# First version of a raw-engine kernel for a residual graph convolution, a five-step gated graph network and two layer norms

A Trainium2 kernel in raw Bass, reviewed for correctness before it was run.

## The reference

~~~python
import numpy as np
import jax
import jax.numpy as jnp
def _softmax(x, axis=-1):
    return jax.nn.softmax(x, axis=axis)
def _gelu(x):
    return jax.nn.gelu(x, approximate=True)
def _silu(x):
    return jax.nn.silu(x)
def _sigmoid(x):
    return jax.nn.sigmoid(x)
def _layernorm(x, axis=-1, eps=1e-05):
    m = jnp.mean(x, axis=axis, keepdims=True)
    v = jnp.var(x, axis=axis, keepdims=True)
    return (x - m) / jnp.sqrt(v + eps)
def _scatter_add(tgt, idx, src, axis=0):
    return tgt.at[idx].add(src)
def _segment_sum(src, seg, n):
    return jax.ops.segment_sum(src, seg, n)
kernel_name = 'mk_adj_resnorm_d2_adj_r2_e33d61'
def setup_inputs(seed: int=0):
    np.random.seed(seed)
    _w = jnp.asarray
    def _rec_inputs():
        import jax
        import jax.numpy as jnp
        _gk = jax.random.key(seed)
        x = -0.0002928 + 1 * jax.random.normal(jax.random.fold_in(_gk, 1), (1354, 256), jnp.float32)
        _a = jax.random.bernoulli(jax.random.fold_in(_gk, 2), 0.00295421, (1354, 1354))
        adj = _a.astype(jnp.int32)
        return (x, adj)
    x, adj = _rec_inputs()
    def _L0_gnn_setup():
        import jax, jax.numpy as jnp
        import numpy as np
        N = 4096
        F_IN = 256
        F_OUT = 256
        key = jax.random.key(seed)
        k1, k2, k3 = jax.random.split(key, 3)
        X = jax.random.normal(k1, (N, F_IN), dtype=jnp.float32)
        adj = jax.random.randint(k2, (N, N), 0, 2, dtype=jnp.int32)
        limit = float(np.sqrt(6.0 / (F_IN + F_OUT)))
        weight = jax.random.uniform(k3, (F_IN, F_OUT), minval=-limit, maxval=limit, dtype=jnp.float32)
        return {'X': X, 'adj': adj, 'weight': weight}
    _L0_gnn_all = _L0_gnn_setup()
    _L0_gnn_in = {k: v for k, v in _L0_gnn_all.items() if k in ('weight',)}
    del _L0_gnn_all
    def _L1_gnn_setup():
        import jax, jax.numpy as jnp
        import numpy as np
        N = 2048
        STATE_DIM = 256
        OUTPUT_DIM = 256
        N_STEPS = 5
        W_STD = 0.02
        def _lin_params(key, out_dim, in_dim):
            W = jax.random.normal(key, (out_dim, in_dim), dtype=jnp.float32) * W_STD
            b = jnp.zeros((out_dim,), dtype=jnp.float32)
            return (W, b)
        key = jax.random.key(seed)
        ks = jax.random.split(key, 10)
        prop_state = jax.random.normal(ks[0], (N, STATE_DIM), dtype=jnp.float32)
        A = jax.random.randint(ks[1], (N, N), 0, 2, dtype=jnp.int64)
        in_W, in_b = _lin_params(ks[2], STATE_DIM, STATE_DIM)
        out_W, out_b = _lin_params(ks[3], STATE_DIM, STATE_DIM)
        r_W, r_b = _lin_params(ks[4], STATE_DIM, 3 * STATE_DIM)
        z_W, z_b = _lin_params(ks[5], STATE_DIM, 3 * STATE_DIM)
        h_W, h_b = _lin_params(ks[6], STATE_DIM, 3 * STATE_DIM)
        o1_W, o1_b = _lin_params(ks[7], STATE_DIM, STATE_DIM)
        o2_W, o2_b = _lin_params(ks[8], OUTPUT_DIM, STATE_DIM)
        return {'prop_state': prop_state, 'A': A, 'in_W': in_W, 'in_b': in_b, 'out_W': out_W, 'out_b': out_b, 'r_W': r_W, 'r_b': r_b, 'z_W': z_W, 'z_b': z_b, 'h_W': h_W, 'h_b': h_b, 'o1_W': o1_W, 'o1_b': o1_b, 'o2_W': o2_W, 'o2_b': o2_b}
    _L1_gnn_all = _L1_gnn_setup()
    _L1_gnn_in = {k: v for k, v in _L1_gnn_all.items() if k in ('in_W', 'in_b', 'out_W', 'out_b', 'r_W', 'r_b', 'z_W', 'z_b', 'h_W', 'h_b', 'o1_W', 'o1_b', 'o2_W', 'o2_b')}
    del _L1_gnn_all
    return {'x': x, 'adj': adj, 'L0_gnn_weight': _L0_gnn_in['weight'], 'L1_gnn_in_W': _L1_gnn_in['in_W'], 'L1_gnn_in_b': _L1_gnn_in['in_b'], 'L1_gnn_out_W': _L1_gnn_in['out_W'], 'L1_gnn_out_b': _L1_gnn_in['out_b'], 'L1_gnn_r_W': _L1_gnn_in['r_W'], 'L1_gnn_r_b': _L1_gnn_in['r_b'], 'L1_gnn_z_W': _L1_gnn_in['z_W'], 'L1_gnn_z_b': _L1_gnn_in['z_b'], 'L1_gnn_h_W': _L1_gnn_in['h_W'], 'L1_gnn_h_b': _L1_gnn_in['h_b'], 'L1_gnn_o1_W': _L1_gnn_in['o1_W'], 'L1_gnn_o1_b': _L1_gnn_in['o1_b'], 'L1_gnn_o2_W': _L1_gnn_in['o2_W'], 'L1_gnn_o2_b': _L1_gnn_in['o2_b']}
def reference(x, adj, L0_gnn_weight, L1_gnn_in_W, L1_gnn_in_b, L1_gnn_out_W, L1_gnn_out_b, L1_gnn_r_W, L1_gnn_r_b, L1_gnn_z_W, L1_gnn_z_b, L1_gnn_h_W, L1_gnn_h_b, L1_gnn_o1_W, L1_gnn_o1_b, L1_gnn_o2_W, L1_gnn_o2_b):
    import jax
    import jax.numpy as jnp
    def _L0_gnn_ref(X, adj, weight):
        import jax, jax.numpy as jnp
        import numpy as np
        N = 4096
        F_IN = 256
        F_OUT = 256
        a = adj.astype(X.dtype)
        support = a.T @ X
        out = support @ weight
        in_degree = a.sum(axis=0)
        norm = jnp.clip(in_degree, 1.0, None) ** (-0.5)
        out = out * norm[:, None]
        return jax.nn.relu(out)
    def _L1_gnn_ref(prop_state, A, in_W, in_b, out_W, out_b, r_W, r_b, z_W, z_b, h_W, h_b, o1_W, o1_b, o2_W, o2_b):
        import jax, jax.numpy as jnp
        import numpy as np
        N = 2048
        STATE_DIM = 256
        OUTPUT_DIM = 256
        N_STEPS = 5
        W_STD = 0.02
        def _lin_params(key, out_dim, in_dim):
            W = jax.random.normal(key, (out_dim, in_dim), dtype=jnp.float32) * W_STD
            b = jnp.zeros((out_dim,), dtype=jnp.float32)
            return (W, b)
        Af = A.astype(prop_state.dtype)
        AfT = Af.T
        state = prop_state
        for _ in range(N_STEPS):
            s_in = state @ in_W.T + in_b
            s_out = state @ out_W.T + out_b
            a_in = Af @ s_in
            a_out = AfT @ s_out
            a = jnp.concatenate([a_in, a_out, state], axis=-1)
            r = jax.nn.sigmoid(a @ r_W.T + r_b)
            z = jax.nn.sigmoid(a @ z_W.T + z_b)
            joined = jnp.concatenate([a_in, a_out, r * state], axis=-1)
            h_hat = jnp.tanh(joined @ h_W.T + h_b)
            state = (1.0 - z) * state + z * h_hat
        out = jnp.tanh(state @ o1_W.T + o1_b) @ o2_W.T + o2_b
        return out
    x = _layernorm(x + _L0_gnn_ref(x, adj, L0_gnn_weight), axis=-1)
    x = _layernorm(x + _L1_gnn_ref(x, adj, L1_gnn_in_W, L1_gnn_in_b, L1_gnn_out_W, L1_gnn_out_b, L1_gnn_r_W, L1_gnn_r_b, L1_gnn_z_W, L1_gnn_z_b, L1_gnn_h_W, L1_gnn_h_b, L1_gnn_o1_W, L1_gnn_o1_b, L1_gnn_o2_W, L1_gnn_o2_b), axis=-1)
    return x
_drawn_inputs = setup_inputs
def setup_inputs(seed=0):
    import zlib
    import numpy as np
    out = dict(_drawn_inputs(seed))
    spreads = {'L1_gnn_in_b': (0.0, 0.525),
     'L1_gnn_out_b': (0.0, 0.539),
     'L1_gnn_r_b': (0.0, 0.8),
     'L1_gnn_z_b': (0.0, 0.8),
     'L1_gnn_h_b': (0.0, 0.776),
     'L1_gnn_o1_b': (0.0, 0.1),
     'L1_gnn_o2_b': (0.0, 0.1)}
    factors = {'L1_gnn_in_W': 5.812, 'L1_gnn_out_W': 6.115, 'L1_gnn_r_W': 8.0, 'L1_gnn_z_W': 8.0}
    for name, (base, spread) in spreads.items():
        noise = np.random.default_rng([zlib.crc32(name.encode()), seed]).standard_normal(out[name].shape)
        drawn = base * np.exp(spread * noise) if base else spread * noise
        out[name] = jnp.asarray(drawn.astype(out[name].dtype))
    for name, factor in factors.items():
        out[name] = (out[name] * factor).astype(out[name].dtype)
    return out
~~~

## The kernel

A first version; none has passed the check yet.

The kernel keeps the whole graph on chip: the adjacency and its transpose sit in SBUF as fp16, and the state is kept both feature-major and node-major. The in/out projections are folded into the gate weights, so each step is two aggregations and three gate products. Near-fp32 accuracy comes from hi/lo fp16 splits (three bf16 parts in the first layer). All five engines run their own streams, ordered by hand-placed semaphores, and the PSUM banks are rotated so that transposes, aggregations and gates overlap.

~~~python
from contextlib import ExitStack
import concourse.bass as bass
from concourse import mybir
ALU = mybir.AluOpType
ACT = mybir.ActivationFunctionType
AX_X = mybir.AxisListType.X
F32 = mybir.dt.float32
F16 = mybir.dt.float16
BF16 = mybir.dt.bfloat16
P = 128
STEPS = 5
EPS = 1e-5
LO = 2048.0
WS = 1024.0
def gated_graph_net(nc: bass.Bass, x, adj, w0, in_W, in_b, out_W, out_b, r_W, r_b, z_W, z_b,
                    h_W, h_b, o1_W, o1_b, o2_W, o2_b, out):
    N, D = x.shape
    NC = -(-N // P)
    NF = N // P
    H = D // P
    TW = 512
    TILES = [(a, min(TW, N - a)) for a in range(0, N, TW)]
    NT = len(TILES)
    CPT = TW // P
    KC = 3 * H
    M6 = 3 * H
    G = M6 * P
    assert H == 2 and NT == 3 and r_W.shape == (D, 3 * D)
    def rows(c):
        return min(P, N - c * P)
    def chunks(t):
        return range(t * CPT, min((t + 1) * CPT, NC))
    def column_runs(t):
        c0, c1 = chunks(t)[0], chunks(t)[-1] + 1
        return [(P, c0, min(c1, NF))] + ([(rows(NF), NF, c1)] if c1 > NF else [])
    with ExitStack() as ctx:
        def sb(name, shape, dt=F32):
            return ctx.enter_context(nc.sbuf_tensor(name, shape, dt))
        def sem(name):
            return ctx.enter_context(nc.semaphore(name))
        A = sb("A", [P, NC, N], F16)
        AT = sb("AT", [P, NC, N], F16)
        X = sb("X", [P, NC, D])
        SnH = sb("SnH", [P, NC, D], F16)
        SnL = sb("SnL", [P, NC, D], F16)
        Sm = sb("Sm", [P, H, N])
        Wh = sb("Wh", [P, KC, G], F16)
        Wl = sb("Wl", [P, KC, G], F16)
        Wp = sb("Wp", [P, KC, G], F16)
        Oh = sb("Oh", [P, 2 * H, D], F16)
        Ol = sb("Ol", [P, 2 * H, D], F16)
        Op = sb("Op", [P, 2 * H, D], F16)
        ident = sb("ident", [P, P])
        ident16 = sb("ident16", [P, P], F16)
        ones16 = sb("ones16", [P, 1], F16)
        b_in = sb("b_in", [P, 2, H])
        b_gate = sb("b_gate", [P, M6])
        b_o1 = sb("b_o1", [P, H])
        b_o2 = sb("b_o2", [P, D])
        v_gate = sb("v_gate", [P, 2, M6])
        rdeg = sb("rdeg", [P, NC])
        cdeg = sb("cdeg", [P, NC])
        norm = sb("norm", [P, NC])
        stats = sb("stats", [P, NC, 6])
        mv = sb("mv", [P, NC, 2])
        rstd = sb("rstd", [P, NC])
        eps = sb("eps", [P, 1])
        relu = sb("relu", [P, 4, D])
        c32 = sb("c32", [P, 2, G])
        uv = sb("uv", [P, 4 * N])
        UVH = uv[:, 0:2 * N].bitcast(F16).rearrange("p (k n) -> p k n", k=2 * H)
        UVL = uv[:, 2 * N:4 * N].bitcast(F16).rearrange("p (k n) -> p k n", k=2 * H)
        gates_raw = uv[:, 0:3 * H * 3 * D].rearrange("p (k m) -> p k m", k=3 * H)
        Tm = uv[:, 0:2 * N].rearrange("p (k n) -> p k n", k=H)
        TH = uv[:, 2 * N:3 * N].bitcast(F16).rearrange("p (k n) -> p k n", k=H)
        TL = uv[:, 3 * N:4 * N].bitcast(F16).rearrange("p (k n) -> p k n", k=H)
        act_mem = sb("act_mem", [P, max(4 * H * TW, 3 * NC * D // 2)])
        gR, gZ, gH = (act_mem[:, q * H * TW:(q + 1) * H * TW].rearrange("p (k n) -> p k n", k=H)
                      for q in range(3))
        rs_mem = act_mem[:, 3 * H * TW:4 * H * TW].bitcast(F16).rearrange("p (s k n) -> p s k n", s=2, k=H)
        rsH, rsL = rs_mem[:, 0], rs_mem[:, 1]
        Y = act_mem[:, 0:3 * NC * D // 2].bitcast(BF16).rearrange("p (s c d) -> p s c d", s=3, c=NC)
        gt_mem = sb("gt_mem", [P, 4 * G])
        gT = gt_mem[:, :].rearrange("p (k g) -> p k g", k=4)
        XB = gt_mem[:, 0:NC * D].rearrange("p (c d) -> p c d", c=NC)
        sf_mem = sb("sf_mem", [P, 2 * N])
        SfH = sf_mem[:, 0:N].bitcast(F16).rearrange("p (k n) -> p k n", k=H)
        SfL = sf_mem[:, N:2 * N].bitcast(F16).rearrange("p (k n) -> p k n", k=H)
        io_raw = sf_mem[:, 0:8 * D].rearrange("p (w k m) -> p w k m", w=4, k=H)
        deg_mem = sb("deg_mem", [P, 2 * N])
        Dr, Dc = deg_mem[:, 0:N], deg_mem[:, N:2 * N]
        w0_sb = deg_mem[:, 0:H * D].rearrange("p (k m) -> p k m", k=H)
        xT = deg_mem[:, H * D:H * D + 4 * D].rearrange("p (s k n) -> p s k n", s=4, k=H)
        yres = deg_mem[:, H * D + 4 * D:H * D + 6 * D].rearrange("p (s d) -> p s d", s=2)
        ps = ctx.enter_context(nc.psum_tensor("ps", [P, 8, TW], F32))
        def ps16(b):
            return ps[:, b, :].bitcast(F16)
        XG = [(0, 4), (4, 8), (8, NC)]
        x_in = [sem(f"x_in{i}") for i in range(3)]
        adj_in = [sem(f"adj_in{c}") for c in range(NC)]
        w0_in = sem("w0_in")
        gates_in = sem("gates_in")
        io_in = sem("io_in")
        bias_in = sem("bias_in")
        ones_ready = sem("ones_ready")
        id_zero = sem("id_zero")
        id_ready = sem("id_ready")
        xT_ps = sem("xT_ps")
        xT_sb = sem("xT_sb")
        y_ps = sem("y_ps")
        y_hi = sem("y_hi")
        y_rest = sem("y_rest")
        y_mid = sem("y_mid")
        y_ready = sem("y_ready")
        at_psA = sem("at_psA")
        at_psB = sem("at_psB")
        at_sbA = sem("at_sbA")
        at_sbB = sem("at_sbB")
        l0_done = sem("l0_done")
        rdeg_ready = sem("rdeg_ready")
        cdeg_ready = sem("cdeg_ready")
        norm_ready = sem("norm_ready")
        relu_ready = sem("relu_ready")
        res_ready = sem("res_ready")
        stat_ready = sem("stat_ready")
        mv_ready = sem("mv_ready")
        clip_ready = sem("clip_ready")
        eps_ready = sem("eps_ready")
        std_ready = sem("std_ready")
        rstd_ready = sem("rstd_ready")
        x1_ready = sem("x1_ready")
        prep_ps = sem("prep_ps")
        prep_sb = sem("prep_sb")
        c32_free = sem("c32_free")
        w_hi = sem("w_hi")
        w_ready = sem("w_ready")
        sm_init = sem("sm_init")
        xb_ready = sem("xb_ready")
        agg_done = sem("agg_done")
        uv_hi = sem("uv_hi")
        uv_lo = sem("uv_lo")
        gate_done = [sem(f"{g}_done") for g in "rzh"]
        gate_sum = sem("gate_sum")
        gate_pre = [sem(f"{g}_pre") for g in "rzh"]
        gate_act = [sem(f"{g}_act") for g in "rzh"]
        rs_m = sem("rs_m")
        rs_hi = sem("rs_hi")
        rs_lo = sem("rs_lo")
        upd = sem("upd")
        s_hi = sem("s_hi")
        s_lo = sem("s_lo")
        tn_ps = sem("tn_ps")
        tn_hi = sem("tn_hi")
        tn_lo = sem("tn_lo")
        o1_done = sem("o1_done")
        tanh_ready = sem("tanh_ready")
        tm_ready = sem("tm_ready")
        t_hi = sem("t_hi")
        t_lo = sem("t_lo")
        o2_done = sem("o2_done")
        y2_ready = sem("y2_ready")
        st2_ready = sem("st2_ready")
        mv2_ready = sem("mv2_ready")
        std2_ready = sem("std2_ready")
        rstd2_ready = sem("rstd2_ready")
        out_ready = sem("out_ready")
        out_written = sem("out_written")
        PAIRS = [6, 0, 2, 4]
        JOBS = ([("gate", k) for k in range(KC)] + [("fuse", k) for k in range(4)]
                + [("vec", 0), ("outw", 0), ("deg", 0), ("deg", 1), ("deg", 2)]
                + [("state", t) for t in range(NT)])
        GATE_ORDER = [0, 1, 2, 3, 4, 5]
        SPLIT_JOBS = [j for j, (kind, k) in enumerate(JOBS)
                      if kind in ("fuse", "outw") or (kind == "gate" and GATE_ORDER[k] >= 4)]
        def pair(j):
            return PAIRS[j % 4]
        AGG = 4
        BANK = {0: (0, 2, 0), 1: (0, 2, 0), 2: (4, 6, 2)}
        TBANK = {0: 4, 1: 0, 2: 0}
        block = ctx.enter_context(nc.Block())
        @block.sync
        def _(sp):
            for g, (a, b) in enumerate(XG):
                full = min(b, NF)
                sp.dma_start(X[:, a:full, :], x[a * P:full * P, :].rearrange("(c p) d -> p c d", p=P)) \
                  .then_inc(x_in[g], 16)
                if full < b:
                    sp.dma_start(X[0:rows(full), full, :], x[full * P:N, :]).then_inc(x_in[g], 16)
                if g == 0:
                    sp.dma_start(w0_sb, w0.rearrange("(k p) m -> p k m", p=P)).then_inc(w0_in, 16)
            for q, w in enumerate((r_W, z_W, h_W)):
                sp.dma_start(gates_raw[:, q * H:(q + 1) * H, :], w.rearrange("(k p) m -> p k m", p=P)) \
                  .then_inc(gates_in, 16)
            for i, w in enumerate((in_W, out_W, o1_W, o2_W)):
                sp.dma_start(io_raw[:, i], w.rearrange("(k p) m -> p k m", p=P)).then_inc(io_in, 16)
            with nc.allow_non_contiguous_dma(reason="biases become columns, once"):
                for i, b in enumerate((in_b, out_b)):
                    sp.dma_start(b_in[:, i, :], b.rearrange("(k p) -> p k", p=P)).then_inc(bias_in, 16)
                for q, b in enumerate((r_b, z_b, h_b)):
                    sp.dma_start(b_gate[:, q * H:(q + 1) * H], b.rearrange("(k p) -> p k", p=P)) \
                      .then_inc(bias_in, 16)
                sp.dma_start(b_o1[:, :], o1_b.rearrange("(k p) -> p k", p=P)).then_inc(bias_in, 16)
            sp.dma_start(b_o2[:, :], o2_b.rearrange("(a d) -> a d", a=1).to_broadcast([P, D])).then_inc(bias_in, 16)
            writes = 0
            for t in range(NT):
                a, b = chunks(t)[0], chunks(t)[-1] + 1
                full = min(b, NF)
                sp.wait_ge(out_ready, b)
                sp.dma_start(out[a * P:full * P, :].rearrange("(c p) d -> p c d", p=P), XB[:, a:full, :]) \
                  .then_inc(out_written, 16)
                writes += 1
                if full < b:
                    sp.dma_start(out[full * P:N, :], XB[0:rows(full), full, :]).then_inc(out_written, 16)
                    writes += 1
            sp.wait_ge(out_written, 16 * writes)
        @block.gpsimd
        def _(pool):
            nc.gpsimd.memset(ident[:, :], 0.0).then_inc(id_zero, 1)
            pool.wait_ge(id_zero, 1)
            nc.gpsimd.affine_select(out=ident[:, :], in_=ident[:, :], compare_op=ALU.not_equal, fill=1.0,
                                    base=0, pattern=[[-1, P]], channel_multiplier=1).then_inc(id_ready, 1)
            for c in range(NC):
                pool.dma_start(A[0:rows(c), c, :], adj[c * P:c * P + rows(c), :]).then_inc(adj_in[c], 16)
            pool.wait_ge(id_ready, 1)
            nc.gpsimd.tensor_copy(ident16[:, :], ident[:, :]).then_inc(id_ready, 1)
            for n, j in enumerate(SPLIT_JOBS):
                kind, k = JOBS[j]
                src = c32[:, n % 2, :]
                if kind == "outw":
                    hi, lo, hp = (w[:, 0:3, :].rearrange("p a b -> p (a b)") for w in (Oh, Ol, Op))
                else:
                    kc = GATE_ORDER[k] if kind == "gate" else k
                    hi, lo, hp = Wh[:, kc, :], Wl[:, kc, :], Wp[:, kc, :]
                pool.wait_ge(prep_sb, j + 1)
                nc.gpsimd.tensor_copy(hi, src).then_inc(w_hi, 1)
                pool.wait_ge(w_hi, n + 1)
                nc.gpsimd.tensor_tensor(lo, src, hi, ALU.subtract).then_inc(c32_free, 1)
                nc.gpsimd.tensor_scalar(hp, hi, 1.0 / LO, None, ALU.mult).then_inc(w_ready, 1)
            pool.wait_ge(prep_sb, SPLIT_JOBS[-1] + 1)
            n = len(SPLIT_JOBS)
            hi, lo, hp = (w[:, 3, :] for w in (Oh, Ol, Op))
            src = c32[:, n % 2, 0:D]
            nc.gpsimd.tensor_copy(hi, src).then_inc(w_hi, 1)
            pool.wait_ge(w_hi, n + 1)
            nc.gpsimd.tensor_tensor(lo, src, hi, ALU.subtract).then_inc(c32_free, 1)
            nc.gpsimd.tensor_scalar(hp, hi, 1.0 / LO, None, ALU.mult).then_inc(w_ready, 1)
            pool.wait_ge(prep_ps, JOBS.index(("vec", 0)) + 1)
            pool.wait_ge(bias_in, 16 * 7)
            for c in range(NC):
                r = rows(c)
                pool.wait_ge(x1_ready, c + 1)
                nc.gpsimd.tensor_tensor(XB[0:r, c, :], X[0:r, c, :], b_o2[0:r, :], ALU.add) \
                  .then_inc(xb_ready, 1)
        @block.tensor
        def _(pe):
            mm = nc.tensor.matmul
            def x_transposes(c):
                r = rows(c)
                g = [i for i, (a, b) in enumerate(XG) if a <= c < b][0]
                pe.wait_ge(x_in[g], 16 * (1 + (c >= NF)) if c >= NF else 16)
                if c >= 4:
                    pe.wait_ge(xT_sb, c - 3)
                for k in range(H):
                    ins = nc.tensor.transpose(ps[:, c % 4, k * P:k * P + r], X[0:r, c, k * P:(k + 1) * P],
                                              ident[0:r, 0:r])
                ins.then_inc(xT_ps, 1)
            def x_times_w0(c):
                r = rows(c)
                pe.wait_ge(xT_sb, c + 1)
                if c == 0:
                    pe.wait_ge(w0_in, 16)
                if c >= 4:
                    pe.wait_ge(y_rest, c - 3)
                for k in range(H):
                    ins = mm(ps[0:r, 4 + c % 4, 0:D], xT[:, c % 4, k, 0:r], w0_sb[:, k, :],
                             start=(k == 0), stop=(k == H - 1))
                ins.then_inc(y_ps, 1)
            pe.wait_ge(id_ready, 1)
            for c in range(NC + 2):
                if c < NC:
                    x_transposes(c)
                if c >= 2:
                    x_times_w0(c - 2)
            pe.wait_ge(id_ready, 2)
            pe.wait_ge(ones_ready, 1)
            pe.wait_ge(y_rest, NC)
            def first_layer(j):
                rj = rows(j)
                pe.wait_ge(adj_in[j], 16)
                if j == 0:
                    pe.wait_ge(y_ready, 1)
                else:
                    pe.wait_ge(y_ready, j + 1)
                for i in range(NC):
                    ri = rows(i)
                    a = A[0:rj, j, i * P:i * P + ri]
                    ins = mm(ps[0:ri, 5, D + i:D + i + 1], a, ones16[0:rj, :],
                             start=(j == 0 and i == 0), stop=(j == NC - 1), skip_group_check=True)
                    for s in range(3):
                        ins = mm(ps[0:ri, i // 2, (i % 2) * D:(i % 2 + 1) * D], a, Y[0:rj, s, j, :],
                                 start=(j == 0 and s == 0 and i % 2 == 0 and i // 2 < 5),
                                 stop=(j == NC - 1 and s == 2), skip_group_check=True)
                    if j == NC - 1:
                        ins.then_inc(l0_done, 1)
            def adj_transposes(j):
                rj = rows(j)
                if j >= 1:
                    pe.wait_ge(at_sbA, j)
                for i in range(6):
                    ins = nc.tensor.transpose(ps16(6)[:, i * P:i * P + rj], A[0:rj, j, i * P:(i + 1) * P],
                                              ident16[0:rj, 0:rj])
                ins.then_inc(at_psA, 1)
                if j >= 1:
                    pe.wait_ge(at_sbB, 2 * j)
                for i in range(6, NC):
                    ri = rows(i)
                    ins = nc.tensor.transpose(ps16(7)[0:ri, (i - 6) * P:(i - 6) * P + rj],
                                              A[0:rj, j, i * P:i * P + ri], ident16[0:rj, 0:rj])
                ins.then_inc(at_psB, 1)
            for j in range(NC):
                pe.wait_ge(adj_in[j], 16)
                adj_transposes(j)
                first_layer(j)
            pe.wait_ge(gates_in, 16 * 3)
            pe.wait_ge(io_in, 16 * 4)
            pe.wait_ge(bias_in, 16 * 7)
            pe.wait_ge(at_sbA, NC)
            pe.wait_ge(at_sbB, 2 * NC)
            for j, (kind, k) in enumerate(JOBS):
                b = pair(j)
                if 1 <= j < 4:
                    pe.wait_ge(relu_ready, min(2 * b + 4, NC))
                    if b == 4:
                        pe.wait_ge(cdeg_ready, 2)
                if j >= 4:
                    pe.wait_ge(prep_sb, j - 3)
                if kind == "gate":
                    kc = GATE_ORDER[k]
                    for m in range(M6):
                        ins = nc.tensor.transpose(ps[:, b + m // 3, (m % 3) * P:(m % 3 + 1) * P],
                                                  gates_raw[:, m, kc * P:(kc + 1) * P], ident[:, :])
                elif kind == "fuse":
                    w, kh = divmod(k, H)
                    if k == 0:
                        pe.wait_ge(prep_sb, 4)
                    for hf in range(2):
                        for m in range(H):
                            ins = mm(ps[:, b + hf, 0:G // 2], io_raw[:, w, m, kh * P:(kh + 1) * P],
                                     gT[:, w * H + m, hf * G // 2:(hf + 1) * G // 2],
                                     start=(m == 0), stop=(m == H - 1))
                elif kind == "vec":
                    first = True
                    for w in range(2):
                        for m in range(M6):
                            for kk in range(H):
                                ins = mm(ps[:, b, w * M6 + m:w * M6 + m + 1],
                                         gT[:, w * H + kk, m * P:(m + 1) * P], b_in[:, w, kk:kk + 1],
                                         start=first, stop=(kk == H - 1), skip_group_check=True)
                                first = False
                elif kind == "outw":
                    for w in range(2):
                        for kk in range(H):
                            for m in range(H):
                                ins = nc.tensor.transpose(
                                    ps[:, b + w, kk * D + m * P:kk * D + (m + 1) * P],
                                    io_raw[:, 2 + w, m, kk * P:(kk + 1) * P], ident[:, :])
                elif kind == "deg":
                    if k == 0:
                        pe.wait_ge(rdeg_ready, NC)
                    jobs = ([(rdeg, c, b + c // CPT, c % CPT) for c in range(2 * CPT)] if k == 0 else
                            [(cdeg, c, b + c // CPT, c % CPT) for c in range(2 * CPT)] if k == 1 else
                            [(d, c, b + n, c - 2 * CPT) for n, d in enumerate((rdeg, cdeg))
                             for c in range(2 * CPT, NC)])
                    for d, c, bank, at in jobs:
                        r = rows(c)
                        ins = mm(ps[:, bank, at * P:at * P + r], d[0:r, c:c + 1].to_broadcast([r, P]),
                                 ident[0:r, 0:r], start=True, stop=True)
                else:
                    for c in chunks(k):
                        r = rows(c)
                        pe.wait_ge(x1_ready, c + 1)
                        for hf in range(H):
                            ins = nc.tensor.transpose(ps[:, b + hf, (c % CPT) * P:(c % CPT) * P + r],
                                                      X[0:r, c, hf * P:(hf + 1) * P], ident[0:r, 0:r])
                ins.then_inc(prep_ps, 1)
            pe.wait_ge(prep_sb, len(JOBS))
            pe.wait_ge(w_ready, len(SPLIT_JOBS) + 1)
            def neighbours(t, ks, first, last):
                a, n = TILES[t]
                for g in range(2 * H):
                    adjacency = AT if g < H else A
                    f = (g % H) * P
                    for k in ks:
                        r = rows(k)
                        for part in (SnH, SnL):
                            ins = mm(ps[:, AGG + g, 0:n], part[0:r, k, f:f + P], adjacency[0:r, k, a:a + n],
                                     start=(first and k == ks[0] and part is SnH),
                                     stop=(last and k == ks[-1] and part is SnL))
                    if last and g % H == H - 1:
                        ins.then_inc(agg_done, 1)
            def gate_products(t, q, m, kcs, first, last):
                a, n = TILES[t]
                col = (q * H + m) * P
                for kc in kcs:
                    if kc < 2 * H:
                        hi, lo = UVH[:, kc, a:a + n], UVL[:, kc, a:a + n]
                    elif q < 2:
                        hi, lo = SfH[:, kc - 2 * H, a:a + n], SfL[:, kc - 2 * H, a:a + n]
                    else:
                        hi, lo = rsH[:, kc - 2 * H, 0:n], rsL[:, kc - 2 * H, 0:n]
                    for w, v in ((Wh, hi), (Wl, hi), (Wp, lo)):
                        ins = mm(ps[:, BANK[t][q] + m, 0:n], w[:, kc, col:col + P], v,
                                 start=(first and kc == kcs[0] and w is Wh),
                                 stop=(last and kc == kcs[-1] and w is Wp))
                return ins
            def state_transposes(t, hi_ready, lo_ready):
                for i, (part, ready) in enumerate(((SfH, hi_ready), (SfL, lo_ready))):
                    pe.wait_ge(*ready)
                    for c in chunks(t):
                        r = rows(c)
                        for hf in range(H):
                            at = (c % CPT) * D + hf * P
                            ins = nc.tensor.transpose(ps16(TBANK[t] + i)[0:r, at:at + P],
                                                      part[:, hf, c * P:c * P + r], ident16[:, :])
                    ins.then_inc(tn_ps, 1)
            def gates(t, st, before_rs=None):
                for q in range(2):
                    for m in range(H):
                        ins = gate_products(t, q, m, range(KC), True, True)
                    ins.then_inc(gate_done[q], 1)
                if BANK[t][2] == BANK[t][0]:
                    pe.wait_ge(gate_pre[0], 2 * NT * st + 2 * t + 2)
                for m in range(H):
                    gate_products(t, 2, m, range(2 * H), True, False)
                if before_rs:
                    before_rs()
                pe.wait_ge(rs_hi, NT * st + t + 1)
                pe.wait_ge(rs_lo, NT * st + t + 1)
                for m in range(H):
                    ins = gate_products(t, 2, m, range(2 * H, KC), False, True)
                ins.then_inc(gate_done[2], 1)
            with pe.Fori(0, STEPS) as st:
                pe.wait_ge(tn_hi, 4 * st + 2)
                pe.wait_ge(tn_lo, 4 * st + 2)
                neighbours(0, range(0, 2 * CPT), True, False)
                state_transposes(2, (s_hi, NT * st + 3), (s_lo, NT * st + 3))
                pe.wait_ge(tn_hi, 4 * st + 4)
                pe.wait_ge(tn_lo, 4 * st + 4)
                neighbours(0, range(2 * CPT, NC), False, True)
                for t in (1, 2):
                    pe.wait_ge(uv_hi, 6 * st + 2 * t)
                    pe.wait_ge(uv_lo, 6 * st + 2 * t)
                    neighbours(t, range(NC), True, True)
                    if t == 1:
                        gates(0, st)
                pe.wait_ge(uv_hi, 6 * st + 6)
                pe.wait_ge(uv_lo, 6 * st + 6)
                state_transposes(0, (s_hi, NT * st + 4), (s_lo, NT * st + 4))
                gates(1, st)
                pe.wait_ge(tn_hi, 4 * st + 5)
                pe.wait_ge(tn_lo, 4 * st + 5)
                gates(2, st, lambda: state_transposes(1, (s_hi, NT * st + 5), (s_lo, NT * st + 5)))
            O1_BANK = (0, 4, 6)
            O2_BANK = (2, 0, 4)
            def out1(t):
                a, n = TILES[t]
                for m in range(H):
                    for kk in range(H):
                        for w, v in ((Oh, SfH), (Ol, SfH), (Op, SfL)):
                            ins = mm(ps[:, O1_BANK[t] + m, 0:n], w[:, kk, m * P:(m + 1) * P],
                                     v[:, kk, a:a + n], start=(kk == 0 and w is Oh),
                                     stop=(kk == H - 1 and w is Op))
                ins.then_inc(o1_done, 1)
            def out2(t):
                pe.wait_ge(t_hi, t + 1)
                pe.wait_ge(t_lo, t + 1)
                for c in chunks(t):
                    r = rows(c)
                    bank, at = O2_BANK[t] + (c % CPT) // 2, (c % 2) * D
                    for kk in range(H):
                        for v, w in ((TH, Oh), (TH, Ol), (TL, Op)):
                            ins = mm(ps[0:r, bank, at:at + D], v[:, kk, c * P:c * P + r], w[:, H + kk, :],
                                     start=(kk == 0 and w is Oh), stop=(kk == H - 1 and w is Op))
                    ins.then_inc(o2_done, 1)
            pe.wait_ge(tn_hi, 4 * STEPS + 2)
            pe.wait_ge(tn_lo, 4 * STEPS + 2)
            out1(0)
            out1(1)
            pe.wait_ge(s_hi, NT * STEPS + 3)
            pe.wait_ge(s_lo, NT * STEPS + 3)
            out1(2)
            out2(0)
            pe.wait_ge(tanh_ready, 4)
            out2(1)
            out2(2)
        @block.scalar
        def _(act):
            def copy(o, i, scale=1.0):
                return nc.scalar.activation(o, i, ACT.Copy, scale=scale)
            for c in range(NC + 2):
                if c < NC:
                    r = rows(c)
                    act.wait_ge(xT_ps, c + 1)
                    if c >= 4:
                        act.wait_ge(y_ps, c - 3)
                    copy(xT[:, c % 4, :, 0:r],
                         ps[:, c % 4, 0:D].rearrange("p (k n) -> p k n", k=H)[:, :, 0:r]).then_inc(xT_sb, 1)
                if c >= 2:
                    e = c - 2
                    r = rows(e)
                    act.wait_ge(y_ps, e + 1)
                    copy(Y[0:r, 0, e, :], ps[0:r, 4 + e % 4, 0:D]).then_inc(y_hi, 1)
                    act.wait_ge(y_rest, e + 1)
                    copy(Y[0:r, 1, e, :], yres[0:r, e % 2, :]).then_inc(y_mid, 1)
            for j in range(NC):
                rj = rows(j)
                act.wait_ge(at_psA, j + 1)
                copy(AT[:, 0:6, j * P:j * P + rj],
                     ps16(6)[:, 0:6 * P].rearrange("p (i n) -> p i n", i=6)[:, :, 0:rj]).then_inc(at_sbA, 1)
            def roots(t, mv_done, done):
                for r, c0, c1 in column_runs(t):
                    act.wait_ge(mv_done, c1)
                    nc.scalar.activation(rstd[0:r, c0:c1], mv[0:r, c0:c1, 1], ACT.Sqrt, bias=eps[0:r, :]) \
                        .then_inc(done, 1)
            act.wait_ge(clip_ready, 4)
            act.wait_ge(eps_ready, 1)
            for r, c0, c1 in ((P, 0, NF), (rows(NF), NF, NC)):
                nc.scalar.activation(norm[0:r, c0:c1], norm[0:r, c0:c1], ACT.Sqrt).then_inc(norm_ready, 1)
            act.wait_ge(norm_ready, 2)
            for c in range(NC):
                r = rows(c)
                act.wait_ge(l0_done, c + 1)
                if c >= 4:
                    act.wait_ge(res_ready, c - 3)
                nc.scalar.activation(relu[0:r, c % 4, :], ps[0:r, c // 2, (c % 2) * D:(c % 2 + 1) * D],
                                     ACT.Relu, scale=norm[0:r, c:c + 1]).then_inc(relu_ready, 1)
                if c == 2 * CPT - 1:
                    roots(0, mv_ready, std_ready)
            roots(1, mv_ready, std_ready)
            split = 0
            for j, (kind, k) in enumerate(JOBS):
                b = pair(j)
                three = ps[:, b:b + 2, 0:G // 2]
                act.wait_ge(prep_ps, j + 1)
                if j == 2:
                    roots(2, mv_ready, std_ready)
                if j in SPLIT_JOBS and split >= 2 and kind != "outw":
                    act.wait_ge(c32_free, split - 1)
                if kind == "gate" and GATE_ORDER[k] < 4:
                    ins = copy(gT[:, GATE_ORDER[k], :].rearrange("p (a g) -> p a g", a=2), three)
                elif kind in ("gate", "fuse"):
                    ins = copy(c32[:, split % 2, :].rearrange("p (a g) -> p a g", a=2), three, WS)
                    split += 1
                elif kind == "vec":
                    ins = copy(v_gate[:, :, :].rearrange("p w m -> p (w m)"), ps[:, b, 0:2 * M6], WS)
                elif kind == "outw":
                    act.wait_ge(c32_free, split)
                    both = ps[:, b:b + 2, :].rearrange("p a b -> p (a b)")
                    copy(c32[:, split % 2, :], both[:, 0:3 * D], WS)
                    ins = copy(c32[:, (split + 1) % 2, 0:D], both[:, 3 * D:4 * D], WS)
                elif kind == "deg":
                    if k < 2:
                        ins = copy((Dr, Dc)[k][:, 0:2 * TW].rearrange("p (a n) -> p a n", a=2), ps[:, b:b + 2, :])
                    else:
                        n = N - 2 * TW
                        copy(Dr[:, 2 * TW:N], ps[:, b, 0:n])
                        ins = copy(Dc[:, 2 * TW:N], ps[:, b + 1, 0:n])
                else:
                    a, n = TILES[k]
                    copy(Sm[:, :, a:a + n], ps[:, b:b + 2, 0:n], LO).then_inc(sm_init, 1)
                    copy(SfH[:, :, a:a + n], ps[:, b:b + 2, 0:n]).then_inc(s_hi, 1)
                    if k < 2:
                        cs = chunks(k)
                        ins = copy(SnH[:, cs[0]:cs[-1] + 1, :], X[:, cs[0]:cs[-1] + 1, :], LO)
                        ins.then_inc(tn_hi, 1)
                    act.wait_ge(s_hi, k + 1)
                    act.sem_inc(prep_sb, 1)
                    continue
                ins.then_inc(prep_sb, 1)
            def neighbours_hi(t, st):
                a, n = TILES[t]
                for s in range(2):
                    act.wait_ge(agg_done, 6 * st + 2 * t + s + 1)
                    copy(UVH[:, s * H:(s + 1) * H, a:a + n], ps[:, AGG + s * H:AGG + (s + 1) * H, 0:n], 1 / LO) \
                        .then_inc(uv_hi, 1)
            def gate(t, st, q, buf, func):
                a, n = TILES[t]
                for m in range(H):
                    act.wait_ge(gate_pre[q], 2 * NT * st + 2 * t + m + 1)
                    nc.scalar.activation(buf[:, m, 0:n], buf[:, m, 0:n], func, scale=1 / WS,
                                         bias=b_gate[:, q * H + m:q * H + m + 1]).then_inc(gate_act[q], 1)
            def gates(t, st, before_h=None):
                a, n = TILES[t]
                gate(t, st, 0, gR, ACT.Sigmoid)
                act.wait_ge(rs_m, NT * st + t + 1)
                copy(rsH[:, :, 0:n], gR[:, :, 0:n], 1 / LO).then_inc(rs_hi, 1)
                gate(t, st, 1, gZ, ACT.Sigmoid)
                if before_h:
                    before_h()
                gate(t, st, 2, gH, ACT.Tanh)
                act.wait_ge(upd, 3 * NT * st + 3 * t + 3)
                copy(SfH[:, :, a:a + n], Sm[:, :, a:a + n], 1 / LO).then_inc(s_hi, 1)
            def state_nodes(t, count):
                act.wait_ge(tn_ps, count)
                c0, full = chunks(t)[0], min(chunks(t)[-1] + 1, NF)
                nf = full - c0
                copy(SnH[:, c0:full, :], ps16(TBANK[t])[:, 0:nf * D].rearrange("p (c d) -> p c d", c=nf), LO) \
                    .then_inc(tn_hi, 1)
                if full <= chunks(t)[-1]:
                    r = rows(full)
                    copy(SnH[0:r, full, :], ps16(TBANK[t])[0:r, nf * D:(nf + 1) * D], LO).then_inc(tn_hi, 1)
            with act.Fori(0, STEPS) as st:
                state_nodes(2, 6 * st + 1)
                neighbours_hi(0, st)
                neighbours_hi(1, st)
                gates(0, st)
                neighbours_hi(2, st)
                state_nodes(0, 6 * st + 3)
                gates(1, st)
                gates(2, st, lambda: state_nodes(1, 6 * st + 5))
            for t in range(NT):
                a, n = TILES[t]
                act.wait_ge(o1_done, t + 1)
                for m in range(H):
                    nc.scalar.activation(Tm[:, m, a:a + n], ps[:, (0, 4, 6)[t] + m, 0:n], ACT.Tanh,
                                         scale=1 / WS, bias=b_o1[:, m:m + 1]).then_inc(tanh_ready, 1)
                act.wait_ge(tm_ready, t + 1)
                copy(TH[:, :, a:a + n], Tm[:, :, a:a + n], 1 / LO).then_inc(t_hi, 1)
            for t in range(NT):
                roots(t, mv2_ready, std2_ready)
        @block.vector
        def _(dve):
            nc.vector.memset(ones16[:, :], 1.0).then_inc(ones_ready, 1)
            nc.vector.memset(eps[:, :], EPS).then_inc(eps_ready, 1)
            def low(o, hi, full):
                return nc.vector.scalar_tensor_tensor(out=o, in0=hi, scalar=-LO, in1=full,
                                                      op0=ALU.mult, op1=ALU.add)
            for c in range(NC):
                r = rows(c)
                dve.wait_ge(y_hi, c + 1)
                if c >= 2:
                    dve.wait_ge(y_ready, c - 1)
                nc.vector.tensor_tensor(yres[0:r, c % 2, :], ps[0:r, 4 + c % 4, 0:D], Y[0:r, 0, c, :],
                                        ALU.subtract).then_inc(y_rest, 1)
                dve.wait_ge(y_mid, c + 1)
                nc.vector.tensor_tensor(Y[0:r, 2, c, :], yres[0:r, c % 2, :], Y[0:r, 1, c, :],
                                        ALU.subtract).then_inc(y_ready, 1)
            for j in range(NC):
                rj = rows(j)
                dve.wait_ge(at_psB, j + 1)
                four = ps16(7)[:, 0:(NF - 6) * P].rearrange("p (i n) -> p i n", i=NF - 6)
                nc.vector.tensor_copy(AT[:, 6:NF, j * P:j * P + rj], four[:, :, 0:rj]).then_inc(at_sbB, 1)
                rl = rows(NF)
                nc.vector.tensor_copy(AT[0:rl, NF, j * P:j * P + rj],
                                      ps16(7)[0:rl, (NF - 6) * P:(NF - 6) * P + rj]).then_inc(at_sbB, 1)
                nc.vector.tensor_reduce(rdeg[0:rj, j:j + 1], A[0:rj, j, :], AX_X, ALU.add).then_inc(rdeg_ready, 1)
            dve.wait_ge(l0_done, NC)
            rl = rows(NF)
            for r, a, b in ((P, 0, NF), (rl, NF, NC)):
                nc.vector.tensor_copy(cdeg[0:r, a:b], ps[0:r, 5, D + a:D + b]).then_inc(cdeg_ready, 1)
            dve.wait_ge(cdeg_ready, 2)
            for r, a, b in ((P, 0, NF), (rl, NF, NC)):
                nc.vector.tensor_scalar(norm[0:r, a:b], cdeg[0:r, a:b], 1.0, None, ALU.max).then_inc(clip_ready, 1)
            dve.wait_ge(clip_ready, 2)
            for r, a, b in ((P, 0, NF), (rl, NF, NC)):
                nc.vector.reciprocal(norm[0:r, a:b], norm[0:r, a:b]).then_inc(clip_ready, 1)
            def layer_norm(t, src, dst, sems):
                s_stat, s_mv, s_std, s_rstd, s_out = sems
                cs = chunks(t)
                for c in cs:
                    nc.vector.bn_stats(stats[0:rows(c), c, :], src[0:rows(c), c, :]).then_inc(s_stat, 1)
                for c in cs:
                    dve.wait_ge(s_stat, c + 1)
                    nc.vector.bn_aggr(mv[0:rows(c), c, :], stats[0:rows(c), c, :]).then_inc(s_mv, 1)
                for r, c0, c1 in column_runs(t):
                    dve.wait_ge(s_std, t + 1 + (c1 > NF))
                    nc.vector.reciprocal(rstd[0:r, c0:c1], rstd[0:r, c0:c1]).then_inc(s_rstd, 1)
                for c in cs:
                    r = rows(c)
                    dve.wait_ge(s_rstd, t + 1 + (c >= NF))
                    nc.vector.tensor_scalar(dst[0:r, c, :], src[0:r, c, :], mv[0:r, c, 0:1], rstd[0:r, c:c + 1],
                                            ALU.subtract, ALU.mult).then_inc(s_out, 1)
            for t in range(NT):
                for c in chunks(t):
                    r = rows(c)
                    dve.wait_ge(relu_ready, c + 1)
                    nc.vector.tensor_tensor(X[0:r, c, :], X[0:r, c, :], relu[0:r, c % 4, :], ALU.add) \
                        .then_inc(res_ready, 1)
                dve.wait_ge(res_ready, chunks(t)[-1] + 1)
                layer_norm(t, X, X, (stat_ready, mv_ready, std_ready, rstd_ready, x1_ready))
            for t in range(NT):
                a, n = TILES[t]
                dve.wait_ge(sm_init, t + 1)
                dve.wait_ge(s_hi, t + 1)
                low(SfL[:, :, a:a + n], SfH[:, :, a:a + n], Sm[:, :, a:a + n]).then_inc(s_lo, 1)
                if t < 2:
                    dve.wait_ge(tn_hi, t + 1)
                    c0, c1 = chunks(t)[0], chunks(t)[-1] + 1
                    nc.vector.scalar_tensor_tensor(
                        out=SnL[:, c0:c1, :], in0=X[:, c0:c1, :], scalar=LO, in1=SnH[:, c0:c1, :],
                        op0=ALU.mult, op1=ALU.subtract).then_inc(tn_lo, 1)
            def neighbours_lo(t, st):
                a, n = TILES[t]
                for s in range(2):
                    dve.wait_ge(uv_hi, 6 * st + 2 * t + s + 1)
                    low(UVL[:, s * H:(s + 1) * H, a:a + n], UVH[:, s * H:(s + 1) * H, a:a + n],
                        ps[:, AGG + s * H:AGG + (s + 1) * H, 0:n]).then_inc(uv_lo, 1)
            def gate(t, st, q, buf):
                a, n = TILES[t]
                dve.wait_ge(gate_done[q], NT * st + t + 1)
                for m in range(H):
                    nc.vector.scalar_tensor_tensor(
                        out=buf[:, m, 0:n], in0=Dr[:, a:a + n], scalar=v_gate[:, 0, q * H + m:q * H + m + 1],
                        in1=ps[:, BANK[t][q] + m, 0:n], op0=ALU.mult, op1=ALU.add).then_inc(gate_sum, 1)
                for m in range(H):
                    dve.wait_ge(gate_sum, 6 * NT * st + 6 * t + 2 * q + m + 1)
                    nc.vector.scalar_tensor_tensor(
                        out=buf[:, m, 0:n], in0=Dc[:, a:a + n], scalar=v_gate[:, 1, q * H + m:q * H + m + 1],
                        in1=buf[:, m, 0:n], op0=ALU.mult, op1=ALU.add).then_inc(gate_pre[q], 1)
            def gates(t, st, before_h=None):
                a, n = TILES[t]
                gate(t, st, 0, gR)
                dve.wait_ge(gate_act[0], 2 * NT * st + 2 * t + 2)
                nc.vector.tensor_tensor(gR[:, :, 0:n], gR[:, :, 0:n], Sm[:, :, a:a + n], ALU.mult) \
                    .then_inc(rs_m, 1)
                dve.wait_ge(rs_hi, NT * st + t + 1)
                low(rsL[:, :, 0:n], rsH[:, :, 0:n], gR[:, :, 0:n]).then_inc(rs_lo, 1)
                gate(t, st, 1, gZ)
                if before_h:
                    before_h()
                gate(t, st, 2, gH)
                dve.wait_ge(gate_act[2], 2 * NT * st + 2 * t + 2)
                nc.vector.scalar_tensor_tensor(out=gH[:, :, 0:n], in0=gH[:, :, 0:n], scalar=LO,
                                               in1=Sm[:, :, a:a + n], op0=ALU.mult,
                                               op1=ALU.subtract).then_inc(upd, 1)
                dve.wait_ge(gate_act[1], 2 * NT * st + 2 * t + 2)
                dve.wait_ge(upd, 3 * NT * st + 3 * t + 1)
                nc.vector.tensor_tensor(gH[:, :, 0:n], gH[:, :, 0:n], gZ[:, :, 0:n], ALU.mult).then_inc(upd, 1)
                dve.wait_ge(upd, 3 * NT * st + 3 * t + 2)
                nc.vector.tensor_tensor(Sm[:, :, a:a + n], Sm[:, :, a:a + n], gH[:, :, 0:n], ALU.add) \
                    .then_inc(upd, 1)
                dve.wait_ge(s_hi, NT * st + 3 + t + 1)
                low(SfL[:, :, a:a + n], SfH[:, :, a:a + n], Sm[:, :, a:a + n]).then_inc(s_lo, 1)
            def state_nodes(t, count):
                dve.wait_ge(tn_ps, count)
                c0, full = chunks(t)[0], min(chunks(t)[-1] + 1, NF)
                nf = full - c0
                b = ps16(TBANK[t] + 1)
                nc.vector.tensor_copy(SnL[:, c0:full, :], b[:, 0:nf * D].rearrange("p (c d) -> p c d", c=nf)) \
                    .then_inc(tn_lo, 1)
                if full <= chunks(t)[-1]:
                    r = rows(full)
                    nc.vector.tensor_copy(SnL[0:r, full, :], b[0:r, nf * D:(nf + 1) * D]).then_inc(tn_lo, 1)
            dve.wait_ge(prep_sb, len(JOBS))
            with dve.Fori(0, STEPS) as st:
                state_nodes(2, 6 * st + 2)
                neighbours_lo(0, st)
                neighbours_lo(1, st)
                gates(0, st)
                neighbours_lo(2, st)
                state_nodes(0, 6 * st + 4)
                gates(1, st)
                gates(2, st, lambda: state_nodes(1, 6 * st + 6))
            def split_tanh(t):
                a, n = TILES[t]
                dve.wait_ge(tanh_ready, 2 * t + 2)
                nc.vector.tensor_scalar(Tm[:, :, a:a + n], Tm[:, :, a:a + n], LO, None, ALU.mult) \
                    .then_inc(tm_ready, 1)
                dve.wait_ge(t_hi, t + 1)
                low(TL[:, :, a:a + n], TH[:, :, a:a + n], Tm[:, :, a:a + n]).then_inc(t_lo, 1)
            def last_norm(t):
                for c in chunks(t):
                    r = rows(c)
                    bank, at = (2, 0, 4)[t] + (c % CPT) // 2, (c % 2) * D
                    dve.wait_ge(o2_done, c + 1)
                    dve.wait_ge(xb_ready, c + 1)
                    nc.vector.scalar_tensor_tensor(out=XB[0:r, c, :], in0=ps[0:r, bank, at:at + D], scalar=1 / WS,
                                                   in1=XB[0:r, c, :], op0=ALU.mult, op1=ALU.add) \
                        .then_inc(y2_ready, 1)
                dve.wait_ge(y2_ready, chunks(t)[-1] + 1)
                layer_norm(t, XB, XB, (st2_ready, mv2_ready, std2_ready, rstd2_ready, out_ready))
            for t in range(NT):
                split_tanh(t)
            for t in range(NT):
                last_norm(t)
_INS = ['x', 'adj', 'L0_gnn_weight', 'L1_gnn_in_W', 'L1_gnn_in_b', 'L1_gnn_out_W', 'L1_gnn_out_b',
        'L1_gnn_r_W', 'L1_gnn_r_b', 'L1_gnn_z_W', 'L1_gnn_z_b', 'L1_gnn_h_W', 'L1_gnn_h_b',
        'L1_gnn_o1_W', 'L1_gnn_o1_b', 'L1_gnn_o2_W', 'L1_gnn_o2_b']
def kernel(**inputs):
    import numpy as _np
    import concourse.bacc as _bacc
    from concourse import mybir as _mybir
    from concourse.bass_utils import run_bass_kernel_spmd as _run
    nc = _bacc.Bacc("TRN2", target_bir_lowering=False, num_devices=1)
    arrays, args = {}, []
    for name in _INS:
        a = _np.ascontiguousarray(inputs[name])
        arrays[f"in_{name}_dram"] = a
        args.append(nc.dram_tensor(f"in_{name}_dram", a.shape, _mybir.dt.from_np(a.dtype),
                                   kind="ExternalInput").ap())
    shape = _np.asarray(inputs['x']).shape
    args.append(nc.dram_tensor("out_0_dram", shape, _mybir.dt.float32, kind="ExternalOutput").ap())
    gated_graph_net(nc, *args)
    r = _run(nc, [arrays], core_ids=[0])
    return r.results[0]["out_0_dram"]
~~~

## The check

The check is the build for the chip, then a run in the instruction-level simulator with its race detector on. The run must end, and the outputs must be finite and agree with the reference within bounds. The ways it can end:

A. it passes
B. a data race: two accesses to the same memory (SBUF, PSUM or DRAM) that nothing orders, a PSUM bank conflict among them
C. a semaphore race: a wait that different increments can meet, or an increment or clear that is not ordered with a wait and can change what the wait sees
D. deadlock or hang: instructions wait on each other for ever, whether the build finds the cycle, the simulator stops, or the run times out
E. NaN or inf turns up in an output or on the way
F. wrong values: finite, but they differ from the reference by more than the check allows
G. a read of memory that was never written or still holds another tile's data, or an access out of bounds
H. the build refuses the kernel: no space, an operand or instruction that the hardware rules do not allow, or a check of the builder such as low-precision accumulation
I. the chip stops the program with an error

## The review, before the run

Sizes: N=1354, NC=11, NF=10, last chunk 74 rows, tiles of 512, 512 and 330.

**Input DMAs.** `adj_in[c]` and `w0_in` each count one DMA. `gates_in`, `io_in` and `bias_in` are waited at their full totals (48, 64, 112).

`x_in[2]` is different. Group (8, 11) issues two DMAs, `X[:, 8:10, :]` and `X[0:74, 10, :]`. Both add 16 to `x_in[2]`, and nothing waits between them. For c=8 and 9, `x_transposes` waits only for 16; only c=10 waits for 32.

The tail DMA's 16, or a mixture of engine completions from both DMAs, can meet the wait for 16 while chunks 8 and 9 are still landing. The Trainium skill's DMA page says completion is not FIFO per issuing engine, and that two in-flight DMAs on one semaphore can fill each other's count. This wait runs very early and deserves the least trust.

**PSUM banks in the step loop.** Tile 1's z gate is written to banks 2 and 3 (`BANK[1][1] = 2`). DVE reads them in `gate(t, st, 1, gZ)`, after its `rs_lo` increment.

PE's last DVE-derived wait in `gates(1)` is `rs_lo`, which precedes that read. Before `gates(2)`, PE waits `tn_hi` and `tn_lo` at 4·st+5. Those come from `state_nodes(0)`, which DVE runs before `gates(1)`.

The first half of tile 2's h gate then writes banks 2 and 3 (`BANK[2][2] = 2`). The `gate_pre` guard is skipped because 2 ≠ 4, and `before_rs` comes only afterwards. So a PE write and a DVE read of the same banks are unordered. The 72 intervening matmuls make an actual overlap unlikely, but they are not an ordering. This is a second real fault, reached later in the run.

The other loop reuses close:
- Banks 0/1 and 2/3 between tiles 0 and 1 are covered by `uv_lo` at 6·st+6.
- Banks 4–7 at the next trip are covered by `tn_lo` at 4·st+2.
- Banks 0/1 for tile 1's transposes are covered by `s_hi` at 3·st+5.

**Output products.** `o2_done` fires per chunk while two chunks share a bank. DVE may therefore read half a bank while PE is still allowed to write the other half. Three `split_tanh` calls normally separate them in time. This is a lesser doubt of the bank-conflict kind.

**Counts.**
- `tn_hi`: 2 + 4·5 = 22, equal to the final wait.
- `s_hi`: 3 + 15 = 18.
- `w_ready`: 7 + 1 = 8.
- `std_ready` and `rstd_ready`: 4.
- `gate_sum`: 6 per tile, and its waits match.
- `c32_free`: 6 before `outw`, which uses both c32 slots.

No cyclic wait was found. `roots(2)` at job 2 needs only DVE work whose relu inputs already exist.

**Overlays.** Y against the gate buffers, `gates_raw` against UV, `io_raw` against Sf, `gT` against XB, and `w0`/`xT`/`yres` against the degree rows are each ordered through PE completion. The reuse of `yres` is covered by `y_mid` and `y_ready`.

**First-layer accumulation.** The degree column at j=0, i=0 clears bank 5, so i=10 may start without `start`. Odd i in banks 0–4 find cleared bits. DVE and ACT read only after all of `l0_done`, so those banks are safe.

**Space and shapes.** SBUF comes to about 212,000 bytes per partition against about 212,800 usable. This is tight but fits. PSUM is exactly full. Matmul outputs are at most 512 columns. Tail rows are read only where they were written.

**Numerics.** `LO`-scaled states stay near 10⁴ and `WS`-scaled weights near 10³, inside fp16 range. The split products keep `Wh·hi + Wl·hi + Wp·lo` consistent. The transposed aggregation directions and the degree-weighted biases match the reference.

The ambiguous `x_in[2]` wait comes first. If same-queue DMAs are taken as ordered, the bank 2/3 race is next.

A 5%, B 36%, C 47%, D 1%, E 1%, F 3%, G 2%, H 4%, I 1%.

Forecast: C.

## The result

The version failed with a semaphore race.

~~~text
SemaphoreRace: PE (I-216) waits for semaphore $102 x_in2 >= 16, which can be met by SP (I-55) (incremented it to 16) and also by SP (I-56) (incremented it to 32): on hardware the wait may pass after either.
~~~

## The repair

A later version passed the same check. Against the failing version:

~~~diff
--- before.py
+++ after.py
@@ -134,7 +134,6 @@
         c32_free = sem("c32_free")
         w_hi = sem("w_hi")
         w_ready = sem("w_ready")
-        sm_init = sem("sm_init")
         xb_ready = sem("xb_ready")
         agg_done = sem("agg_done")
         uv_hi = sem("uv_hi")
@@ -257,7 +256,7 @@
             def x_transposes(c):
                 r = rows(c)
                 g = [i for i, (a, b) in enumerate(XG) if a <= c < b][0]
-                pe.wait_ge(x_in[g], 16 * (1 + (c >= NF)) if c >= NF else 16)
+                pe.wait_ge(x_in[g], 16 * (1 + (XG[g][1] > NF)))
                 if c >= 4:
                     pe.wait_ge(xT_sb, c - 3)
                 for k in range(H):
@@ -428,8 +427,10 @@
                     for m in range(H):
                         ins = gate_products(t, q, m, range(KC), True, True)
                     ins.then_inc(gate_done[q], 1)
-                if BANK[t][2] == BANK[t][0]:
+                if t < 2:
                     pe.wait_ge(gate_pre[0], 2 * NT * st + 2 * t + 2)
+                else:
+                    pe.wait_ge(gate_pre[1], 2 * NT * st + 2 * t)
                 for m in range(H):
                     gate_products(t, 2, m, range(2 * H), True, False)
                 if before_rs:
@@ -567,15 +568,11 @@
                         ins = copy(Dc[:, 2 * TW:N], ps[:, b + 1, 0:n])
                 else:
                     a, n = TILES[k]
-                    copy(Sm[:, :, a:a + n], ps[:, b:b + 2, 0:n], LO).then_inc(sm_init, 1)
                     copy(SfH[:, :, a:a + n], ps[:, b:b + 2, 0:n]).then_inc(s_hi, 1)
                     if k < 2:
                         cs = chunks(k)
-                        ins = copy(SnH[:, cs[0]:cs[-1] + 1, :], X[:, cs[0]:cs[-1] + 1, :], LO)
-                        ins.then_inc(tn_hi, 1)
-                    act.wait_ge(s_hi, k + 1)
-                    act.sem_inc(prep_sb, 1)
-                    continue
+                        copy(SnH[:, cs[0]:cs[-1] + 1, :], X[:, cs[0]:cs[-1] + 1, :], LO).then_inc(tn_hi, 1)
+                    ins = copy(Sm[:, :, a:a + n], ps[:, b:b + 2, 0:n], LO)
                 ins.then_inc(prep_sb, 1)
             def neighbours_hi(t, st):
                 a, n = TILES[t]
@@ -690,7 +687,7 @@
                 layer_norm(t, X, X, (stat_ready, mv_ready, std_ready, rstd_ready, x1_ready))
             for t in range(NT):
                 a, n = TILES[t]
-                dve.wait_ge(sm_init, t + 1)
+                dve.wait_ge(prep_sb, JOBS.index(("state", t)) + 1)
                 dve.wait_ge(s_hi, t + 1)
                 low(SfL[:, :, a:a + n], SfH[:, :, a:a + n], Sm[:, :, a:a + n]).then_inc(s_lo, 1)
                 if t < 2:
@@ -772,7 +769,7 @@
                 for c in chunks(t):
                     r = rows(c)
                     bank, at = (2, 0, 4)[t] + (c % CPT) // 2, (c % 2) * D
-                    dve.wait_ge(o2_done, c + 1)
+                    dve.wait_ge(o2_done, min(c // 2 * 2 + 2, NC))
                     dve.wait_ge(xb_ready, c + 1)
                     nc.vector.scalar_tensor_tensor(out=XB[0:r, c, :], in0=ps[0:r, bank, at:at + D], scalar=1 / WS,
                                                    in1=XB[0:r, c, :], op0=ALU.mult, op1=ALU.add) \
~~~

## Which parts matter

Each of these was run through the same check:

- the repair without its part at lines 137 to 137 (from `sm_init = sem("sm_init")`) of the failing version: passed the check
- only the part of the repair at lines 260 to 260 (from `pe.wait_ge(x_in[g], 16 * (1 + (c >= NF)) if c >= NF else 16)`) of the failing version: failed with a data race ("PsumBankConflict: PSUM bank conflict (core 0): PE WRITE(ps) and the earlier DVE READ(ps) both use PSUM bank 2, partitions 0-31, and nothing orders them: the earlier instruction is DVE instruction #150 and engine PE is only synchronized with DVE instructions through #149. Two engines may not access one 2048-byte PSUM bank within the same 32-partition quadrant at the same time, reads included and whether or not their bytes overlap (here partitions 0-127 on DVE and 0-127 on PE): the bank is one single-ported RAM per partition and the hardware does not arbit")
- the repair without its part at lines 431 to 433 (from `if BANK[t][2] == BANK[t][0]:`) of the failing version: failed with a data race ("PsumBankConflict: PSUM bank conflict (core 0): PE WRITE(ps) and the earlier DVE READ(ps) both use PSUM bank 2, partitions 0-31, and nothing orders them: the earlier instruction is DVE instruction #150 and engine PE is only synchronized with DVE instructions through #149. Two engines may not access one 2048-byte PSUM bank within the same 32-partition quadrant at the same time, reads included and whether or not their bytes overlap (here partitions 0-127 on DVE and 0-127 on PE): the bank is one single-ported RAM per partition and the hardware does not arbit")
- the repair without its part at lines 574 to 578 (from `ins = copy(SnH[:, cs[0]:cs[-1] + 1, :], X[:, cs[0]:cs[-1] + 1, :], LO)`) of the failing version: read memory that it had not written, or went out of bounds ("RuntimeError: Attempt to read data for sbuf tensor Sm (id: 11) accessed memory that's uninitialized")
- only the part of the repair at lines 431 to 433 (from `if BANK[t][2] == BANK[t][0]:`) of the failing version: failed with a semaphore race, as before
- only the part of the repair at lines 570 to 570 (from `copy(Sm[:, :, a:a + n], ps[:, b:b + 2, 0:n], LO).then_inc(sm_init, 1)`) of the failing version: failed with a semaphore race, as before

## Why

**The fault.** Group 2 of `XG = [(0, 4), (4, 8), (8, NC)]` is loaded by two DMAs. With N = 1354, NC is 11 and NF is 10, so `full = min(b, NF)` gives 10 and `full < b` holds.

SP therefore issues `X[:, 8:10, :]` and then `X[0:rows(full), full, :]`. Each ends in `.then_inc(x_in[g], 16)` on the same `x_in[2]`, with no wait between them.

PE waits with `pe.wait_ge(x_in[g], 16 * (1 + (c >= NF)) if c >= NF else 16)`. For c = 8 and c = 9 that is 16; only c = 10 asks for 32. The semaphore ends at 32, so a wait for 16 is a wait for half the total. The half may come from the tail DMA instead of the one that brings chunks 8 and 9.

The tool says this: `x_in2 >= 16` "can be met by" I-55, the increment to 16, and also by I-56, the increment to 32. The two increments match the two DMAs in code order. I-216 must be the wait at c = 8 or c = 9, the only waits for 16 on that semaphore.

**What removes it.** The new line 260, `16 * (1 + (XG[g][1] > NF))`, makes the count depend on the group. Groups 0 and 1 still wait for 16, and group 2 waits for 32 at all three chunks. A full total needs both DMAs, so this is a cure. With only that part, the semaphore race is gone and the run stops at a bank conflict.

**The second fault.** That conflict was already in the failing version. `BANK[2]` is `(4, 6, 2)`, so tile 2's h gate writes banks 2 and 3, which held tile 1's z gate. The guard `if BANK[t][2] == BANK[t][0]` skips tile 2.

Count DVE's data instructions from 1, leaving out waits. There are 116 before the loop. The first trip adds 2 for `state_nodes(2, …)`, 4 for `neighbours_lo` on tiles 0 and 1, 18 for `gates(0, st)`, 2 for `neighbours_lo(2, st)` and 1 for `state_nodes(0, …)`, reaching 143. In `gates(1, st)` the r gate takes 144 to 147, `rs_m` is 148 and the `rs_lo` instruction is 149. Number 150 is the first z read of bank 2.

The message has PE synchronized "through #149" and the conflict at #150, so this count fits it exactly.

The repair's `else` branch waits for `gate_pre[1]` at `2 * NT * st + 2 * t`. For tile 2 that is 6·st + 4, reached when both z halves of tile 1 are past their PSUM reads. For t < 2 the wait is unchanged. The repair without lines 431 to 433 fails with this conflict, so this part is needed as well. That part alone leaves the first fault in place.

**The rest.**
- Deleting `sm_init` at line 137 is tidying: the repair passes without it.
- Lines 570, 574 to 578 and 693 move the `Sm` copy last and let it increment `prep_sb`. Without lines 574 to 578 the copy is deleted and never put back, hence the uninitialized read of `Sm`. That shows only that the pieces belong together. No run shows that the old order was faulty.
- The new line 775 waits for both chunks of a bank. In the old code, after `o2_done` for chunk 0, nothing orders PE's writes of chunk 1 to the same bank against DVE's read. By reading this is a third fault, but its effect on the check is not run.

## On a chip

It could do harm: the Trainium skill's page "DMA: Bandwidth & Descriptors" says a shared semaphore can reach its count before the earlier DMA has landed, and that this was observed on trn2 as stale partitions. By that page's rule, the 74-row tail uses at most 2 DMA engines, so the sequencer writes at least 14 of its 16 at once. PE could then transpose chunks 8 or 9 of `X` too early, though eight chunks of earlier work may hide it; no chip run is shown.

## The review in hindsight

The review forecast C and named the exact wait. The deciding step was to count the increments of `x_in[2]` per group: two DMAs of 16 with nothing between, against a wait for 16 at c = 8 and 9. It also saw that the wait runs very early, so it would be reported before anything in the step loop.

Its second finding, the skipped `gate_pre` guard for banks 2 and 3, is borne out by the part runs. Its reasoning that PE's last DVE-derived wait is `rs_lo` agrees with the tool's #149 and #150.

One step was underweighted: for `o2_done` it saw that PE "is still allowed to write the other half", but called it a lesser doubt because "Three `split_tanh` calls normally separate them in time". That is timing, not ordering. Those calls wait on `tanh_ready` and `t_hi`, which trace back, at the latest, to `out1(2)`, and PE issues that before `out2(0)`. They therefore order nothing against chunk 1's writes. The repair tightened that wait, although no run isolates it.

## What to carry to other kernels

When several DMAs in flight increment one semaphore, check every wait for less than the full total, and consider a semaphore for each transfer; a partial count does not say which transfer landed. Check ragged tails especially, since they can add a second DMA to one group and not to the others. When PSUM banks rotate through a table, check each bank's previous reader for every row of the table, because a guard that compares two entries of one row can skip the row whose bank came from another tile. Applying one fix at a time can show a second fault hidden behind the first.
